# Placing the encoder-tile PE transposes between the matmuls of the following step, for the chunks after each chunk of the second encoder run

A Trainium2 kernel in raw Bass, reviewed for correctness before it was run.

## The reference

~~~python
import numpy as np
import jax
import jax.numpy as jnp
def _softmax(x, axis=-1):
    return jax.nn.softmax(x, axis=axis)
def _gelu(x):
    return jax.nn.gelu(x, approximate=True)
def _silu(x):
    return jax.nn.silu(x)
def _sigmoid(x):
    return jax.nn.sigmoid(x)
def _layernorm(x, axis=-1, eps=1e-05):
    m = jnp.mean(x, axis=axis, keepdims=True)
    v = jnp.var(x, axis=axis, keepdims=True)
    return (x - m) / jnp.sqrt(v + eps)
def _scatter_add(tgt, idx, src, axis=0):
    return tgt.at[idx].add(src)
def _segment_sum(src, seg, n):
    return jax.ops.segment_sum(src, seg, n)
kernel_name = 'mk_rec_standalone_d1_rec_r8_7edb0b'
def setup_inputs(seed: int=0):
    np.random.seed(seed)
    _w = jnp.asarray
    def _rec_inputs():
        import jax
        import jax.numpy as jnp
        _rk = jax.random.key(seed)
        r_x = -0.000520686 + 1.00062 * jax.random.normal(jax.random.fold_in(_rk, 1), (512, 2, 1024), jnp.float32)
        return r_x
    r_x = _rec_inputs()
    def _L0_rec_setup():
        import jax, jax.numpy as jnp
        import numpy as np
        B, L, D, F = (1024, 2, 1024, 4096)
        key = jax.random.key(seed)
        k1, k2, k3 = jax.random.split(key, 3)
        scale = 1.0 / np.sqrt(D)
        x = jax.random.normal(k1, (B, L, D), dtype=jnp.float32)
        W_enc = jax.random.normal(k2, (L, D, F), dtype=jnp.float32) * scale
        b_enc = jnp.zeros((F,), dtype=jnp.float32)
        W_dec = jax.random.normal(k3, (L, F, D), dtype=jnp.float32) * scale
        b_dec = jnp.zeros((L, D), dtype=jnp.float32)
        return {'x': x, 'W_enc': W_enc, 'b_enc': b_enc, 'W_dec': W_dec, 'b_dec': b_dec}
    _L0_rec_all = _L0_rec_setup()
    _L0_rec_in = {k: v for k, v in _L0_rec_all.items() if k in ('W_enc', 'b_enc', 'W_dec', 'b_dec')}
    del _L0_rec_all
    return {'r_x': r_x, 'L0_rec_W_enc': _L0_rec_in['W_enc'], 'L0_rec_b_enc': _L0_rec_in['b_enc'], 'L0_rec_W_dec': _L0_rec_in['W_dec'], 'L0_rec_b_dec': _L0_rec_in['b_dec']}
def reference(r_x, L0_rec_W_enc, L0_rec_b_enc, L0_rec_W_dec, L0_rec_b_dec):
    import jax
    import jax.numpy as jnp
    def _L0_rec_ref(x, W_enc, b_enc, W_dec, b_dec):
        import jax, jax.numpy as jnp
        import numpy as np
        B, L, D, F = (1024, 2, 1024, 4096)
        f = jax.nn.relu(jnp.einsum('bld,ldf->bf', x, W_enc) + b_enc)
        x_hat = jnp.einsum('bf,lfd->bld', f, W_dec) + b_dec
        return x_hat
    y = _L0_rec_ref(r_x, L0_rec_W_enc, L0_rec_b_enc, L0_rec_W_dec, L0_rec_b_dec)
    return y
_drawn_inputs = setup_inputs
def setup_inputs(seed=0):
    import zlib
    import numpy as np
    out = dict(_drawn_inputs(seed))
    spreads = {'L0_rec_b_enc': (0.0, 0.1), 'L0_rec_b_dec': (0.0, 0.1)}
    factors = {}
    for name, (base, spread) in spreads.items():
        noise = np.random.default_rng([zlib.crc32(name.encode()), seed]).standard_normal(out[name].shape)
        drawn = base * np.exp(spread * noise) if base else spread * noise
        out[name] = jnp.asarray(drawn.astype(out[name].dtype))
    for name, factor in factors.items():
        out[name] = (out[name] * factor).astype(out[name].dtype)
    return out
~~~

## The kernel before

This version passed the check below.

~~~python
from contextlib import ExitStack
import concourse.bass as bass
from concourse import mybir
def autoencoder_kernel(nc, xT, w_enc, b_enc, w_dec, b_dec, outT):
    F32 = mybir.dt.float32
    F32R = mybir.dt.float32r
    ACT = mybir.ActivationFunctionType
    ALU = mybir.AluOpType
    P = 128
    K, B = xT.shape
    LAYERS, F, D = w_dec.shape
    HB = B // 2
    C = 512
    PAIRS = 8
    RAW = 4
    WARM = 12
    assert LAYERS == 2 and K == 2 * PAIRS * P and B == 512 and D == 2 * C and F == 8 * C
    RUNS = [("enc1", True, [0, 1, 2, 3], 0), ("enc2", False, [0, 1, 2, 3], 0), ("dec1", False, [0, 1], 0),
            ("dec2", True, [0, 1], 0), ("dec3", True, [1, 0], PAIRS), ("dec4", False, [1, 0], PAIRS)]
    CHUNKS = [(r, kind, four, c, base) for r, (kind, four, cs, base) in enumerate(RUNS) for c in cs]
    UNBROKEN = 11
    EMPTIED = [0 if n == UNBROKEN else 1 for n in range(len(CHUNKS))]
    STEPS = len(CHUNKS) * PAIRS
    RUN_FIRST = [PAIRS * next(n for n, ch in enumerate(CHUNKS) if ch[0] == r) for r in range(len(RUNS))]
    RUN_LAST = [PAIRS * max(n for n, ch in enumerate(CHUNKS) if ch[0] == r) for r in range(len(RUNS))]
    FOUR = [CHUNKS[s // PAIRS][2] for s in range(STEPS)]
    BLOCKS = []
    for s in range(STEPS):
        before = BLOCKS[-1][1] if s else 0
        BLOCKS.append((before + 2, before + (4 if FOUR[s] else 3)))
    COPIES = {"enc1": 3, "enc2": 0, "dec1": 3, "dec2": 2, "dec3": 2, "dec4": 0}
    SUMS = {"enc1": 3, "enc2": 4, "dec1": 0, "dec2": 2, "dec3": 2, "dec4": 4}
    FOLDS = {"enc1": 0, "enc2": 0, "dec1": 0, "dec2": 5, "dec3": 5, "dec4": 0}
    FOLDED = [16 * sum(FOLDS[ch[1]] * e for ch, e in zip(CHUNKS[:n], EMPTIED))
              for n in range(len(CHUNKS) + 1)]
    COPIED = [sum(COPIES[ch[1]] * e for ch, e in zip(CHUNKS[:n], EMPTIED)) for n in range(len(CHUNKS) + 1)]
    SUMMED = [sum(SUMS[ch[1]] * e for ch, e in zip(CHUNKS[:n], EMPTIED)) for n in range(len(CHUNKS) + 1)]
    FREES = {"enc1": [(True, 1), (True, 2), (True, 3), (False, 1)],
             "enc2": [(False, 2), (False, 3), (False, 4)],
             "dec4": [(False, 2), (False, 3), (False, 4)],
             "dec1": [(True, 1), (True, 2), (True, 3)],
             "dec2": [(True, 1), (True, 2), (False, 1), (False, 2)],
             "dec3": [(True, 1), (True, 2), (False, 1), (False, 2)]}
    def by_dma(s):
        return 4 <= s < PAIRS
    def dve_sums_of(s):
        if by_dma(s):
            return 2
        return 3 if FOUR[s] else 1
    W_SUMS = [0]
    for s in range(STEPS):
        W_SUMS.append(W_SUMS[-1] + dve_sums_of(s))
    TILE_STEP = [1, 2, 3, 4, 5, 5, 6, 6]
    TILED = [n for n, ch in enumerate(CHUNKS)
             if n and (CHUNKS[n - 1][1] == "enc2" or CHUNKS[n - 1][1] == "dec4")]
    def form_step(r, i):
        return i - 1 if r == 0 else RUN_LAST[r - 1] + 2 + (11 * i + 3) // 7
    FORMS_AT = {}
    for r in range(len(RUNS)):
        for i in range(PAIRS):
            FORMS_AT.setdefault(form_step(r, i), []).append((r, i))
    w_enc = w_enc.rearrange("l d f -> (l d) f").rearrange("(i p h) f -> i h p f", h=2, p=P)
    x_pairs = xT.rearrange("(i p h) b -> p i h b", h=2, p=P)
    with ExitStack() as ctx:
        def sbuf(name, shape, dt=F32):
            return ctx.enter_context(nc.sbuf_tensor(name, shape, dt))
        def sem(name):
            return ctx.enter_context(nc.semaphore(name))
        place = sbuf("place", [P, 76, HB])
        forms = sbuf("forms", [P, PAIRS, 2, 4, HB], F32R)
        w_raw = sbuf("w_raw", [P, RAW, 4 * C])
        w_split = sbuf("w_split", [P, 2, 2, 2, 2 * C], F32R)
        s_sum = sbuf("s_sum", [P, 2, HB])
        ident = sbuf("ident", [P, P])
        zeros = sbuf("zeros", [P, C], mybir.dt.bfloat16)
        b_enc_sb = sbuf("b_enc_sb", [P, F // P])
        b_dec_sb = sbuf("b_dec_sb", [P, LAYERS * D // P])
        sums = ctx.enter_context(nc.psum_tensor("sums", [P, 8, C], F32))
        w_loaded = [sem(f"w_loaded{s}") for s in range(RAW)]
        w_summed = [sem(f"w_summed{s}") for s in range(RAW)]
        x_loaded = [sem(f"x_loaded{i}") for i in range(PAIRS + 1)]
        piece_loaded = [sem(f"piece_loaded{i}") for i in range(3)]
        begun_hi = sem("begun_hi")
        begun_lo = sem("begun_lo")
        bias_loaded = sem("bias_loaded")
        zeros_set = sem("zeros_set")
        ident_set = sem("ident_set")
        w_sums_done = sem("w_sums_done")
        hi_done = sem("hi_done")
        lo_done = sem("lo_done")
        form_begun = sem("form_begun")
        form_summed = sem("form_summed")
        form_hi = sem("form_hi")
        form_lo = sem("form_lo")
        multiplied = sem("multiplied")
        copied = sem("copied")
        summed = sem("summed")
        folded = sem("folded")
        transposed = sem("transposed")
        tile_out = sem("tile_out")
        tail_out = [sem("tail_out_act"), sem("tail_out_dve")]
        stored = sem("stored")
        T_PLACE = 72
        X_PLACE = [56, 60, 64, 68, 0, 4, T_PLACE, 48]
        X_AGAIN = 0
        def pair_place(r, i):
            if r < 2:
                return (X_AGAIN if r == 1 and i == PAIRS - 1 else X_PLACE[i]), 2
            q = i + RUNS[r][3]
            return (q // 4) * 16 + (q % 4) * 2, 8
        def whole(block):
            return place[:, block:block + 4, :].rearrange("p (m h) b -> p m (h b)", m=2)
        def out_place(n):
            _, kind, _, c, _ = CHUNKS[n]
            if kind in ("enc1", "enc2"):
                a, b = 8 * (1 + 2 * c), 8 * (2 + 2 * c)
                return a, b, a + 4, b + 4
            if c == 0:
                return 64, T_PLACE, 20, 68
            return 0, 8, 12, 4
        V_PLACE, U2, U3 = 16, 24, 28
        OUT_PLACE = 32
        TAIL_BANK = [6, 7, 0, 1, 2, 3, 6, 7]
        def w_pos(s, p, n=1):
            return w_raw[:, s % RAW, p * C:(p + n) * C]
        def split(s, q, part):
            n = 2 if q == 0 or FOUR[s] else 1
            return w_split[:, s % 2, q, part, 0:n * C]
        def banks(p):
            return sums[:, 2 * p:2 * p + 2, :]
        def form_counts(r, i):
            return r * PAIRS + i + 1
        block = ctx.enter_context(nc.Block())
        def store_tile(queue, e, t):
            row = e * D + t * P
            src = OUT_PLACE + e * 16 + 2 * t
            queue.dma_start(outT[row:row + P, :], place[:, src:src + 2, :]).then_inc(stored, 16)
        @block.sync
        def _(sp):
            def load_w(s):
                _, kind, four, c, base = CHUNKS[s // PAIRS]
                i = s % PAIRS + base
                if kind in ("enc1", "enc2"):
                    cols = slice(c * 2 * C, (c + 1) * 2 * C)
                    top, low = w_enc[i, 0, :, cols], w_enc[i, 1, :, cols]
                else:
                    row = (i // 4) * 8 * P + (i % 4) * P
                    top, low = w_dec[c, row:row + P, :], w_dec[c, row + 4 * P:row + 5 * P, :]
                if s >= RAW:
                    sp.wait_ge(lo_done, 2 * (s - RAW + 1))
                if four:
                    sp.dma_start(w_pos(s, 0, 2), top).then_inc(w_loaded[s % RAW], 16)
                    sp.dma_start(w_pos(s, 2, 2), low).then_inc(w_loaded[s % RAW], 16)
                else:
                    sp.dma_start(w_pos(s, 0), top[:, C:2 * C]).then_inc(w_loaded[s % RAW], 16)
                    sp.dma_start(w_pos(s, 1, 2), low).then_inc(w_loaded[s % RAW], 16)
            def load_x(i, block, loaded):
                sp.dma_start(whole(block), x_pairs[:, i, :, :]).then_inc(loaded, 16)
            def store(e):
                for t in range(8):
                    if e == 1:
                        sp.wait_ge(tile_out, 32 + t + 1)
                    else:
                        sp.wait_ge(tail_out[t % 2], t // 2 + (1 if t < 4 else 3))
                    if e == 1 or t not in (4, 6):
                        store_tile(sp, e, t)
            first_x = whole(X_PLACE[0])
            sp.dma_start(first_x[:, 0, :], x_pairs[:, 0, 0, :]).then_inc(piece_loaded[0], 16)
            sp.dma_start(w_pos(0, 0), w_enc[0, 0, :, 0:C]).then_inc(piece_loaded[1], 16)
            sp.dma_start(first_x[:, 1, :], x_pairs[:, 0, 1, :]).then_inc(x_loaded[0], 16)
            sp.dma_start(w_pos(0, 1), w_enc[0, 0, :, C:2 * C]).then_inc(piece_loaded[2], 16)
            sp.dma_start(w_pos(0, 3), w_enc[0, 1, :, C:2 * C]).then_inc(w_loaded[0], 16)
            sp.dma_start(w_pos(0, 2), w_enc[0, 1, :, 0:C]).then_inc(w_loaded[0], 16)
            for s in range(1, RAW):
                load_x(s, X_PLACE[s], x_loaded[s])
                load_w(s)
            sp.dma_start(b_enc_sb[:], b_enc).then_inc(bias_loaded, 16)
            sp.dma_start(b_dec_sb[:], b_dec).then_inc(bias_loaded, 16)
            for s in range(RAW, PAIRS):
                load_x(s, X_PLACE[s], x_loaded[s])
                load_w(s)
            again = form_step(1, 4) + RAW
            for s in range(PAIRS, STEPS):
                load_w(s)
                if s == again:
                    sp.wait_ge(form_lo, form_counts(1, 4))
                    load_x(PAIRS - 1, X_AGAIN, x_loaded[PAIRS])
            store(1)
            store(0)
            sp.wait_ge(stored, 16 * 16)
        @block.gpsimd
        def _(pool):
            nc.gpsimd.memset(ident[:], 0.0).then_inc(ident_set, 1)
            pool.wait_ge(ident_set, 1)
            nc.gpsimd.affine_select(out=ident[:], in_=ident[:], compare_op=ALU.not_equal, fill=1.0,
                                    base=0, pattern=[[-1, P]], channel_multiplier=1).then_inc(ident_set, 1)
            for s in range(PAIRS):
                if by_dma(s):
                    pool.wait_ge(w_loaded[s % RAW], 32 * (s // RAW + 1))
                    pool.dma_start(w_pos(s, 1), w_pos(s, 0),
                                   accum_op=ALU.add).then_inc(w_summed[s % RAW], 16)
            def fold(dst, src):
                pool.dma_start(whole(dst), whole(src), accum_op=ALU.add).then_inc(folded, 16)
            for n, (_, kind, _, _, _) in enumerate(CHUNKS):
                if not FOLDS[kind] or not EMPTIED[n]:
                    continue
                y11, y12, y21, y22 = out_place(n)
                pool.wait_ge(copied, COPIED[n + 1])
                fold(y11, U2)
                pool.wait_ge(summed, SUMMED[n + 1])
                fold(U3, V_PLACE)
                fold(y21, V_PLACE)
                pool.wait_ge(folded, FOLDED[n] + 48)
                fold(y12, U3)
                fold(y22, U3)
        @block.scalar
        def _(act):
            def hi(s, q):
                act.wait_ge(w_loaded[s % RAW], 32 * (s // RAW + 1))
                if by_dma(s):
                    act.wait_ge(w_summed[s % RAW], 16)
                if q or not by_dma(s):
                    act.wait_ge(w_sums_done, W_SUMS[s + 1])
                if s >= 2:
                    act.wait_ge(multiplied, BLOCKS[s - 2][q])
                n = 2 if q == 0 or FOUR[s] else 1
                nc.scalar.copy(split(s, q, 0), w_pos(s, 2 * q, n)).then_inc(hi_done, 1)
            def form_his(r, i):
                at, kh = pair_place(r, i)
                if r < 2:
                    act.wait_ge(x_loaded[PAIRS if r == 1 and i == PAIRS - 1 else i], 16)
                else:
                    act.wait_ge(tile_out, 16 if r < 4 else 32)
                if r > 0:
                    act.wait_ge(multiplied, BLOCKS[RUN_LAST[r - 1] + i][1])
                if RUNS[r][1]:
                    nc.scalar.copy(forms[:, i, 0, 0:3:2, :],
                                   place[:, at:at + kh + 2:kh + 1, :]).then_inc(form_hi, 1)
                    act.wait_ge(form_summed, form_counts(r, i))
                    nc.scalar.copy(forms[:, i, 0, 1:4:2, :], s_sum[:]).then_inc(form_hi, 1)
                else:
                    nc.scalar.copy(forms[:, i, 0, 1, :], place[:, at + kh, :]).then_inc(form_hi, 1)
                    act.wait_ge(form_summed, form_counts(r, i))
                    nc.scalar.copy(forms[:, i, 0, 0:3:2, :], s_sum[:]).then_inc(form_hi, 1)
            def copy_out(n, k):
                kind = CHUNKS[n][1]
                y11, y12, y21, y22 = out_place(n)
                if kind == "enc1":
                    dst, p = [(y11, 0), (y12, 1), (y21, 2)][k]
                    if n >= 2:
                        act.wait_ge(form_lo, form_counts(0, 7) if n == 2 else form_counts(1, 3))
                elif kind == "dec1":
                    dst, p = [(y22, 0), (y11, 1), (y12, 2)][k]
                    if n == 8:
                        act.wait_ge(transposed, 32)
                    else:
                        act.wait_ge(form_lo, form_counts(3, 3))
                else:
                    dst, p = [(U2, 0), (U3, 1)][k]
                    act.wait_ge(form_lo, form_counts(3, PAIRS - 1))
                    act.wait_ge(summed, SUMMED[n])
                    act.wait_ge(folded, FOLDED[n])
                act.wait_ge(multiplied, BLOCKS[n * PAIRS + PAIRS - 1][0] - 2 + p + 1)
                negative = kind != "enc1" and dst in (y22, U3)
                nc.scalar.activation(whole(dst), banks(p), ACT.Copy,
                                     scale=-1.0 if negative else 1.0).then_inc(copied, 1)
            def tile(t):
                c, j = t // 8, t % 8
                act.wait_ge(transposed, t + 1)
                src = sums[:, 6 + t % 2, :]
                if c < 4:
                    if t == 0:
                        act.wait_ge(bias_loaded, 32)
                        act.wait_ge(form_lo, form_counts(1, PAIRS - 1))
                    at = 16 * c + 2 * j
                    col = c * 8 + j
                    nc.scalar.activation(place[:, at:at + 2, :], src, ACT.Relu,
                                         bias=b_enc_sb[:, col:col + 1]).then_inc(tile_out, 1)
                else:
                    if t == 32:
                        act.wait_ge(form_lo, form_counts(5, PAIRS - 1))
                    at = OUT_PLACE + 16 + 2 * j
                    col = D // P + j
                    nc.scalar.activation(place[:, at:at + 2, :], src, ACT.Identity,
                                         bias=b_dec_sb[:, col:col + 1]).then_inc(tile_out, 1)
            at, kh = pair_place(0, 0)
            act.wait_ge(piece_loaded[0], 16)
            nc.scalar.copy(forms[:, 0, 0, 0, :], place[:, at, :]).then_inc(begun_hi, 1)
            act.wait_ge(piece_loaded[1], 16)
            nc.scalar.copy(split(0, 0, 0)[:, 0:C], w_pos(0, 0)).then_inc(begun_hi, 1)
            act.wait_ge(x_loaded[0], 16)
            nc.scalar.copy(forms[:, 0, 0, 2, :], place[:, at + kh + 1, :]).then_inc(form_hi, 1)
            act.wait_ge(form_summed, 1)
            nc.scalar.copy(forms[:, 0, 0, 1:4:2, :], s_sum[:]).then_inc(form_hi, 1)
            act.wait_ge(w_sums_done, 1)
            nc.scalar.copy(split(0, 0, 0)[:, C:2 * C], w_pos(0, 1)).then_inc(hi_done, 1)
            for s in range(STEPS):
                n, k = s // PAIRS, s % PAIRS
                if s:
                    hi(s, 0)
                emptied = n > 0 and EMPTIED[n - 1]
                if emptied and k == 1 and COPIES[CHUNKS[n - 1][1]] > 2:
                    copy_out(n - 1, 2)
                hi(s, 1)
                if emptied and k == 0 and COPIES[CHUNKS[n - 1][1]] > 1:
                    copy_out(n - 1, 0)
                    copy_out(n - 1, 1)
                for r, i in FORMS_AT.get(s, ()):
                    form_his(r, i)
                for m in TILED:
                    for j in range(8):
                        if s == m * PAIRS + TILE_STEP[j] + 2:
                            tile(TILED.index(m) * 8 + j)
            for j in range(8):
                if TILE_STEP[j] + 2 >= PAIRS:
                    tile(32 + j)
            def last_tile(j, half, ready):
                act.wait_ge(transposed, 40 + ready)
                b = slice(0, 2) if half is None else slice(half, half + 1)
                at = OUT_PLACE + 2 * j
                src = sums[:, TAIL_BANK[j], :].rearrange("p (h b) -> p h b", h=2)
                nc.scalar.activation(place[:, at + b.start:at + b.stop, :], src[:, b, :], ACT.Identity,
                                     bias=b_dec_sb[:, j:j + 1]).then_inc(tail_out[0], 1)
            last_tile(0, None, 1)
            last_tile(2, None, 3)
            last_tile(4, 1, 5)
            last_tile(6, 1, 7)
            last_tile(4, 0, 9)
            last_tile(6, 0, 11)
            act.wait_ge(tail_out[0], 5)
            store_tile(act, 0, 4)
            act.wait_ge(tail_out[0], 6)
            store_tile(act, 0, 6)
        @block.vector
        def _(dve):
            def add(out, a, b, op=ALU.add):
                return nc.vector.tensor_tensor(out, a, b, op)
            def w_sums(s):
                first = W_SUMS[s]
                dve.wait_ge(w_loaded[s % RAW], 32 * (s // RAW + 1))
                if by_dma(s):
                    dve.wait_ge(w_summed[s % RAW], 16)
                else:
                    dst, src = (1, 0) if FOUR[s] else (0, 2)
                    add(w_pos(s, dst), w_pos(s, dst), w_pos(s, src)).then_inc(w_sums_done, 1)
                    if not FOUR[s]:
                        return
                    first += 1
                    dve.wait_ge(w_sums_done, first)
                add(w_pos(s, 3), w_pos(s, 3), w_pos(s, 1)).then_inc(w_sums_done, 1)
                dve.wait_ge(w_sums_done, first + 1)
                add(w_pos(s, 2), w_pos(s, 2), w_pos(s, 3)).then_inc(w_sums_done, 1)
            def lo(s, q):
                dve.wait_ge(hi_done, 2 * s + q + 1)
                n = 2 if q == 0 or FOUR[s] else 1
                add(split(s, q, 1), w_pos(s, 2 * q, n), split(s, q, 0).bitcast(F32),
                    ALU.subtract).then_inc(lo_done, 1)
            def form_sums(r, i):
                at, kh = pair_place(r, i)
                if r < 2:
                    dve.wait_ge(x_loaded[PAIRS if r == 1 and i == PAIRS - 1 else i], 16)
                else:
                    dve.wait_ge(tile_out, 16 if r < 4 else 32)
                if r or i:
                    dve.wait_ge(form_lo, form_counts(r, i) - 1)
                if RUNS[r][1]:
                    add(s_sum[:, 0, :], place[:, at + kh + 1, :], place[:, at + 1, :],
                        ALU.subtract).then_inc(form_begun, 1)
                    dve.wait_ge(form_begun, form_counts(r, i))
                    add(s_sum[:, 1, :], s_sum[:, 0, :], place[:, at, :]).then_inc(form_summed, 1)
                else:
                    add(s_sum[:], place[:, at:at + kh + 1:kh, :], place[:, at + 1:at + kh + 2:kh, :],
                        ALU.subtract).then_inc(form_begun, 1)
                    dve.wait_ge(form_begun, form_counts(r, i))
                    add(s_sum[:, 1, :], s_sum[:, 1, :], s_sum[:, 0, :],
                        ALU.subtract).then_inc(form_summed, 1)
            def form_lo_direct(r, i):
                at, kh = pair_place(r, i)
                dve.wait_ge(form_hi, 2 * form_counts(r, i) - 1)
                if RUNS[r][1]:
                    add(forms[:, i, 1, 0:3:2, :], place[:, at:at + kh + 2:kh + 1, :],
                        forms[:, i, 0, 0:3:2, :].bitcast(F32), ALU.subtract)
                else:
                    add(forms[:, i, 1, 1, :], place[:, at + kh, :],
                        forms[:, i, 0, 1, :].bitcast(F32), ALU.subtract)
            def form_lo_sums(r, i):
                dve.wait_ge(form_hi, 2 * form_counts(r, i))
                which = slice(1, 4, 2) if RUNS[r][1] else slice(0, 3, 2)
                dve.wait_ge(form_summed, form_counts(r, i))
                add(forms[:, i, 1, which, :], s_sum[:], forms[:, i, 0, which, :].bitcast(F32),
                    ALU.subtract).then_inc(form_lo, 1)
            def take_out(n, k):
                kind = CHUNKS[n][1]
                y11, y12, y21, y22 = (whole(at) for at in out_place(n))
                u2, v = whole(U2), whole(V_PLACE)
                ready = BLOCKS[n * PAIRS + PAIRS - 1][0] - 2
                before = SUMMED[n]
                sub = ALU.subtract
                if k == 1 and before:
                    dve.wait_ge(summed, before)
                if kind == "enc1":
                    dve.wait_ge(copied, COPIED[n] + k)
                    if k == 1:
                        dve.wait_ge(multiplied, ready + 4)
                        op = add(y22, banks(3), y11, sub)
                    elif k == 2:
                        dve.wait_ge(summed, before + 1)
                        op = add(y12, y22, y12, sub)
                    else:
                        op = add(y21, y21, y22, sub)
                elif kind in ("enc2", "dec4"):
                    if n < len(CHUNKS) - 1:
                        dve.wait_ge(multiplied, ready + (1 if k <= 2 else k - 1))
                    else:
                        dve.wait_ge(multiplied, BLOCKS[STEPS - 3][1] + 2 * (1 if k <= 2 else k - 1))
                    if kind == "dec4":
                        dve.wait_ge(folded, FOLDED[n])
                    if k == 1:
                        op = add(y22, y12 if kind == "enc2" else y22, banks(0), sub)
                    elif k == 2 and kind == "enc2":
                        op = add(y21, y21, banks(0))
                    elif k == 2:
                        op = add(y21, banks(0), y21, sub)
                    elif k == 3:
                        op = add(y11, y11, banks(1))
                    else:
                        op = add(y12, y12, banks(2))
                else:
                    first = kind == "dec2" or n == UNBROKEN + 1
                    if k == 1:
                        dve.wait_ge(copied, COPIED[n])
                        dve.wait_ge(folded, FOLDED[n])
                        dve.wait_ge(multiplied, ready + 3)
                        op = add(y21, y22 if first else y21, banks(2), sub)
                    else:
                        dve.wait_ge(copied, COPIED[n + 1])
                        dve.wait_ge(multiplied, ready + 4)
                        op = add(v, banks(3), u2, sub)
                op.then_inc(summed, 1)
            nc.vector.memset(zeros[:], 0.0).then_inc(zeros_set, 1)
            at, kh = pair_place(0, 0)
            dve.wait_ge(begun_hi, 1)
            add(forms[:, 0, 1, 0, :], place[:, at, :], forms[:, 0, 0, 0, :].bitcast(F32),
                ALU.subtract).then_inc(begun_lo, 1)
            dve.wait_ge(begun_hi, 2)
            add(split(0, 0, 1)[:, 0:C], w_pos(0, 0), split(0, 0, 0)[:, 0:C].bitcast(F32),
                ALU.subtract).then_inc(begun_lo, 1)
            form_sums(0, 0)
            dve.wait_ge(piece_loaded[2], 16)
            add(w_pos(0, 1), w_pos(0, 1), w_pos(0, 0)).then_inc(w_sums_done, 1)
            dve.wait_ge(form_hi, 1)
            add(forms[:, 0, 1, 2, :], place[:, at + kh + 1, :], forms[:, 0, 0, 2, :].bitcast(F32),
                ALU.subtract)
            form_lo_sums(0, 0)
            dve.wait_ge(hi_done, 1)
            add(split(0, 0, 1)[:, C:2 * C], w_pos(0, 1), split(0, 0, 0)[:, C:2 * C].bitcast(F32),
                ALU.subtract).then_inc(lo_done, 1)
            dve.wait_ge(w_loaded[0], 32)
            dve.wait_ge(w_sums_done, 1)
            add(w_pos(0, 3), w_pos(0, 3), w_pos(0, 1)).then_inc(w_sums_done, 1)
            dve.wait_ge(w_sums_done, 2)
            add(w_pos(0, 2), w_pos(0, 2), w_pos(0, 3)).then_inc(w_sums_done, 1)
            for s in range(STEPS):
                n, k = s // PAIRS, s % PAIRS
                kind = CHUNKS[n - 1][1] if n and EMPTIED[n - 1] else None
                if k == 1 and kind in ("enc2", "dec4"):
                    for m in range(1, 5):
                        take_out(n - 1, m)
                if k == 1 and kind in ("dec2", "dec3"):
                    take_out(n - 1, 1)
                for r, i in FORMS_AT.get(s, ()):
                    form_sums(r, i)
                late = s < PAIRS or k == 1 and kind in ("dec2", "dec3")
                if s + 1 < STEPS and not late:
                    w_sums(s + 1)
                if s:
                    lo(s, 0)
                if k == 1 and kind in ("dec2", "dec3"):
                    take_out(n - 1, 2)
                if k == 1 and kind == "enc1":
                    take_out(n - 1, 1)
                lo(s, 1)
                if late:
                    w_sums(s + 1)
                for r, i in FORMS_AT.get(s, ()):
                    form_lo_direct(r, i)
                    form_lo_sums(r, i)
                if k == 1 and kind == "enc1":
                    take_out(n - 1, 2)
                    take_out(n - 1, 3)
            def last_tile(j, half, ready):
                dve.wait_ge(transposed, 40 + ready)
                b = slice(0, 2) if half is None else slice(half, half + 1)
                at = OUT_PLACE + 2 * j
                src = sums[:, TAIL_BANK[j], :].rearrange("p (h b) -> p h b", h=2)
                nc.vector.tensor_scalar(place[:, at + b.start:at + b.stop, :], src[:, b, :],
                                        b_dec_sb[:, j:j + 1], None, ALU.add).then_inc(tail_out[1], 1)
            def last_sum(m):
                dve.wait_ge(multiplied, BLOCKS[STEPS - 3][1] + 5 + m)
                y12 = whole(out_place(len(CHUNKS) - 1)[1])[:, m, :]
                add(y12, y12, sums[:, 4 + m, :]).then_inc(summed, 1)
            for m in range(1, 4):
                take_out(len(CHUNKS) - 1, m)
            last_sum(0)
            last_tile(1, None, 2)
            last_tile(3, None, 4)
            last_tile(5, 1, 6)
            last_tile(7, 1, 8)
            last_sum(1)
            last_tile(5, 0, 10)
            last_tile(7, 0, 12)
        @block.tensor
        def _(pe):
            def multiply(s, products, rows=(0, 1), signal=True):
                n, k = s // PAIRS, s % PAIRS
                r, kind, four, c, _ = CHUNKS[n]
                if n * PAIRS == RUN_FIRST[r] and s > 0:
                    pe.wait_ge(form_lo, form_counts(r, k))
                for p in products:
                    q = p // 2
                    if s == 0 and p == 0:
                        pe.wait_ge(begun_lo, 2)
                    elif s == 0 and p == 1:
                        pe.wait_ge(form_lo, 1)
                        pe.wait_ge(lo_done, 1)
                    elif p % 2 == 0:
                        pe.wait_ge(hi_done, 2 * s + q + 1)
                        pe.wait_ge(lo_done, 2 * s + q + 1)
                    begins = k == 0 and n != UNBROKEN + 1
                    if begins and n > 0:
                        old = FREES[CHUNKS[n - 1][1]]
                        if p < len(old):
                            copy, number = old[p]
                            if copy:
                                pe.wait_ge(copied, COPIED[n - 1] + number)
                            else:
                                pe.wait_ge(summed, SUMMED[n - 1] + number)
                        elif kind == "dec2":
                            pe.wait_ge(tile_out, 32)
                    cols = slice((p % 2) * C, (p % 2 + 1) * C)
                    w_hi, w_lo = split(s, q, 0)[:, cols], split(s, q, 1)[:, cols]
                    for m in rows:
                        out = sums[:, 2 * p + m, :]
                        v_hi = forms[:, k, 0, p, m * P:(m + 1) * P]
                        v_lo = forms[:, k, 1, p, m * P:(m + 1) * P]
                        nc.tensor.matmul(out, v_hi, w_hi, start=k == 0 and n != UNBROKEN + 1, stop=False)
                        nc.tensor.matmul(out, v_lo, w_hi, start=False, stop=False)
                        last = nc.tensor.matmul(out, v_hi, w_lo, start=False,
                                                stop=k == PAIRS - 1 and n != UNBROKEN)
                    if signal:
                        last.then_inc(multiplied, 1)
            def transpose(n, j, bank, blocks=(0, 1, 2, 3), signal=True):
                y11, y12, y21, y22 = out_place(n)
                top, low = (y11, y21) if j < 4 else (y12, y22)
                for b in blocks:
                    at = (top if b < 2 else low) + (b % 2) * 2 + (j % 4) // 2
                    src = place[:, at, (j % 2) * P:(j % 2 + 1) * P]
                    last = nc.tensor.transpose(sums[:, bank, b * P:(b + 1) * P], src, ident[:])
                if signal:
                    last.then_inc(transposed, 1)
            pe.wait_ge(zeros_set, 1)
            for _ in range(WARM):
                nc.tensor.matmul(sums[:, 7, :], zeros[:, 0:P], zeros[:], start=True, stop=True)
            for s in range(STEPS):
                n, k = s // PAIRS, s % PAIRS
                if s < STEPS - 2:
                    multiply(s, range(4 if FOUR[s] else 3))
                elif s == STEPS - 2:
                    multiply(s, [0])
                    multiply(s + 1, [0])
                if n in TILED:
                    for j in range(8):
                        if TILE_STEP[j] == k:
                            t = TILED.index(n) * 8 + j
                            if t == 0:
                                pe.wait_ge(ident_set, 2)
                            if j == 0:
                                pe.wait_ge(summed, SUMMED[n])
                            if t >= 2:
                                pe.wait_ge(tile_out, t - 1)
                            transpose(n - 1, j, 6 + t % 2)
            n = len(CHUNKS) - 1
            multiply(STEPS - 2, [1])
            multiply(STEPS - 1, [1])
            multiply(STEPS - 2, [2], rows=[0], signal=False)
            multiply(STEPS - 1, [2], rows=[0])
            multiply(STEPS - 2, [2], rows=[1], signal=False)
            pe.wait_ge(summed, SUMMED[n] + 3)
            for j in range(4):
                if j < 2:
                    pe.wait_ge(tile_out, 38 + j + 1)
                transpose(n, j, TAIL_BANK[j])
            for j in range(4, 8):
                if j >= 6:
                    pe.wait_ge(tail_out[j % 2], 1)
                transpose(n, j, TAIL_BANK[j], blocks=[2, 3])
            multiply(STEPS - 1, [2], rows=[1])
            pe.wait_ge(summed, SUMMED[n] + 4)
            for j in range(4, 8):
                pe.wait_ge(tail_out[j % 2], j // 2 + 1)
                transpose(n, j, TAIL_BANK[j], blocks=[0], signal=False)
            pe.wait_ge(summed, SUMMED[n] + 5)
            for j in range(4, 8):
                transpose(n, j, TAIL_BANK[j], blocks=[1])
def kernel(r_x, L0_rec_W_enc, L0_rec_b_enc, L0_rec_W_dec, L0_rec_b_dec):
    import numpy as np
    import concourse.bacc as bacc
    from concourse.bass_utils import run_bass_kernel_spmd
    x, w_enc, b_enc, w_dec, b_dec = (np.asarray(a) for a in (
        r_x, L0_rec_W_enc, L0_rec_b_enc, L0_rec_W_dec, L0_rec_b_dec))
    batch, layers, width = x.shape
    arrays = {
        "xT": np.ascontiguousarray(x.reshape(batch, layers * width).T),
        "w_enc": np.ascontiguousarray(w_enc),
        "b_enc": np.ascontiguousarray(b_enc.reshape(-1, 128).T),
        "w_dec": np.ascontiguousarray(w_dec),
        "b_dec": np.ascontiguousarray(b_dec.reshape(-1, 128).T),
    }
    nc = bacc.Bacc("TRN2", target_bir_lowering=False, num_devices=1)
    args = [nc.dram_tensor(name, a.shape, mybir.dt.from_np(a.dtype), kind="ExternalInput").ap()
            for name, a in arrays.items()]
    out = nc.dram_tensor("outT", (layers * width, batch), mybir.dt.float32, kind="ExternalOutput").ap()
    autoencoder_kernel(nc, *args, out)
    result = run_bass_kernel_spmd(nc, [arrays], core_ids=[0])
    outT = result.results[0]["outT"]
    return np.ascontiguousarray(outT.T).reshape(batch, layers, width)
~~~

## The change

The 128-column transposes that turn each finished encoder chunk into feature tiles used to run as a burst of four after a whole PE step. They are now spread one at a time between the three split-precision matmuls of the next step's products, so that PE work of two kinds alternates instead of coming in lumps. `multiply` takes a list of tiles and calls `transpose_block` at two points per product row. The new helper carries the waits at a tile's first block and the signal at its last. The final decoder chunk keeps its transposes after the step, because its tail has its own order.

~~~diff
--- before.py
+++ after.py
@@ -510,9 +510,10 @@
             last_tile(5, 0, 10)
             last_tile(7, 0, 12)
         @block.tensor
         def _(pe):
-            def multiply(s, products, rows=(0, 1), signal=True):
+            def multiply(s, products, rows=(0, 1), signal=True, tiles=()):
+                done = 0
                 n, k = s // PAIRS, s % PAIRS
                 r, kind, four, c, _ = CHUNKS[n]
                 if n * PAIRS == RUN_FIRST[r] and s > 0:
                     pe.wait_ge(form_lo, form_counts(r, k))
@@ -543,13 +544,29 @@
                         out = sums[:, 2 * p + m, :]
                         v_hi = forms[:, k, 0, p, m * P:(m + 1) * P]
                         v_lo = forms[:, k, 1, p, m * P:(m + 1) * P]
                         nc.tensor.matmul(out, v_hi, w_hi, start=k == 0 and n != UNBROKEN + 1, stop=False)
+                        if done < 4 * len(tiles):
+                            transpose_block(n - 1, tiles[done // 4], done % 4)
+                            done += 1
                         nc.tensor.matmul(out, v_lo, w_hi, start=False, stop=False)
+                        if done < 4 * len(tiles):
+                            transpose_block(n - 1, tiles[done // 4], done % 4)
+                            done += 1
                         last = nc.tensor.matmul(out, v_hi, w_lo, start=False,
                                                 stop=k == PAIRS - 1 and n != UNBROKEN)
                     if signal:
                         last.then_inc(multiplied, 1)
+            def transpose_block(n, j, b):
+                t = TILED.index(n + 1) * 8 + j
+                if b == 0:
+                    if t == 0:
+                        pe.wait_ge(ident_set, 2)
+                    if j == 0:
+                        pe.wait_ge(summed, SUMMED[n + 1])
+                    if t >= 2:
+                        pe.wait_ge(tile_out, t - 1)
+                transpose(n, j, 6 + t % 2, [b], b == 3)
             def transpose(n, j, bank, blocks=(0, 1, 2, 3), signal=True):
                 y11, y12, y21, y22 = out_place(n)
                 top, low = (y11, y21) if j < 4 else (y12, y22)
                 for b in blocks:
@@ -562,24 +579,20 @@
             for _ in range(WARM):
                 nc.tensor.matmul(sums[:, 7, :], zeros[:, 0:P], zeros[:], start=True, stop=True)
             for s in range(STEPS):
                 n, k = s // PAIRS, s % PAIRS
+                woven = n in TILED and n < len(CHUNKS) - 1
                 if s < STEPS - 2:
-                    multiply(s, range(4 if FOUR[s] else 3))
+                    multiply(s, range(4 if FOUR[s] else 3),
+                             tiles=[j for j in range(8) if woven and TILE_STEP[j] + 1 == k])
                 elif s == STEPS - 2:
                     multiply(s, [0])
                     multiply(s + 1, [0])
-                if n in TILED:
+                if n in TILED and not woven:
                     for j in range(8):
                         if TILE_STEP[j] == k:
-                            t = TILED.index(n) * 8 + j
-                            if t == 0:
-                                pe.wait_ge(ident_set, 2)
-                            if j == 0:
-                                pe.wait_ge(summed, SUMMED[n])
-                            if t >= 2:
-                                pe.wait_ge(tile_out, t - 1)
-                            transpose(n - 1, j, 6 + t % 2)
+                            for b in range(4):
+                                transpose_block(n - 1, j, b)
             n = len(CHUNKS) - 1
             multiply(STEPS - 2, [1])
             multiply(STEPS - 1, [1])
             multiply(STEPS - 2, [2], rows=[0], signal=False)
~~~

## The check

The check is the build for the chip, then a run in the instruction-level simulator with its race detector on. The run must end, and the outputs must be finite and agree with the reference within bounds. The ways it can end:

A. it passes
B. a data race: two accesses to the same memory (SBUF, PSUM or DRAM) that nothing orders, a PSUM bank conflict among them
C. a semaphore race: a wait that different increments can meet, or an increment or clear that is not ordered with a wait and can change what the wait sees
D. deadlock or hang: instructions wait on each other for ever, whether the build finds the cycle, the simulator stops, or the run times out
E. NaN or inf turns up in an output or on the way
F. wrong values: finite, but they differ from the reference by more than the check allows
G. a read of memory that was never written or still holds another tile's data, or an access out of bounds
H. the build refuses the kernel: no space, an operand or instruction that the hardware rules do not allow, or a check of the builder such as low-precision accumulation
I. the chip stops the program with an error

## The review, before the run

**Coverage.** `TILED` is [5, 6, 7, 8, 15], and `woven` holds for 5 to 8. `TILE_STEP[j] + 1 == k` gives k=2:[0], 3:[1], 4:[2], 5:[3], 6:[4,5], 7:[6,7], so all eight tiles are issued. Chunks 5 to 8 have three products (enc2, and dec1 for 8). Each step therefore has 3×2×2 = 12 slots against at most 8 blocks, and no block is dropped. Tile one fills product 0 and tile two fills product 1.

**Helper indices.** `transpose_block(n - 1, ...)` computes `TILED.index(n + 1)` and `SUMMED[n + 1]` on the shifted n. These equal the old `TILED.index(n)` and `SUMMED[n]`. `b == 3` signals `transposed` once per tile, so its total is unchanged.

**PSUM banks and written bits.** Woven products write banks 0 to 5; transposes write banks 6 and 7. By the Trainium skill's PSUM page, a starting matmul clears bits only in its own bank, so the open sums survive. Transposes already ran inside open groups at step boundaries. Weaving starts at k=2, so no `start` matmul is involved. Banks 6 and 7 were last used by enc1's product 3. The `summed` wait at j=0 of chunk 5 covers DVE's read of them.

**Bank reuse.** Tile t waits `tile_out >= t - 1`, so tile t-2, which used the same bank, has been read out. ACT meanwhile reads only the other bank. Chunk 9 does not touch 6 or 7. Chunk 10's fourth product waits `tile_out, 32`.

**Deadlock, the place that deserves the least trust.** Tile j is now transposed in PE step TS[j]+1, and ACT reads it at step TS[j]+2. PE's wait needs tile j-2, which ACT finishes at TS[j-2]+2. For j=2..7 that gives ACT steps 3, 4, 5, 6, 7, 7 against PE steps 4, 5, 6, 6, 7, 7.

The tight cases are j=5, 6 and 7, where both engines are in the same step. ACT issues `hi(s, 0)` and `hi(s, 1)` before `tile`. Those wait only for `multiplied` of step s-2, w_sums and loads. The tile read at ACT step s needs PE step s-1, which needs only ACT and DVE work up to s-1. DVE's `lo` and `form_sums` do not wait on the current PE step. No cycle closes.

For j=0 and 1 the awaited tiles are read at the next chunk's k=0, well before k=2 and 3.

**Chunk 8 into 9.** ACT's `copy_out(8, 0)` at s=72 waits `transposed, 32` before it runs tiles 30 and 31. Transposing those needs only tiles 28 and 29, read at s=71. The wait is met in PE step 71. `form_lo` for (2,7) comes from DVE step 69, so step 71 is not starved.

**Races on `place`.** For encoder c, transposes j<4 read blocks 16c+8..15 and j>=4 read 16c+16..23. Tiles j<4 write 16c..16c+7 and j>=4 write 16c+8..15. `tile(4)` waits its own transpose, which follows all of j<4 in PE order, so nothing is overwritten early. dec1's copies into 64..75 overlap encoder c=3's y12 and y22, and are held by the explicit `transposed, 32`. No reader or writer of these blocks relies on `multiplied` implying a transpose.

**Other semaphores.** `multiplied` still increments once per product, so `BLOCKS` and the `hi` reuse waits hold. `tile_out`, `summed` and `transposed` each keep a single incrementing engine. The `ident_set` wait precedes the first transpose.

**Chunk 15.** The loop over b calls the same four transposes with the same waits and one signal. At `STEPS - 2` (k=6), tiles 6 and 7 follow the two `[0]` products as before.

**Build and numerics.** Shapes, dtypes and operands are unchanged. The late definition of `transpose_block` resolves at call time. Matmul order within each bank is the same, so sums are identical.

A 0.93, B 0.02, C 0.01, D 0.02, E 0.003, F 0.01, G 0.002, H 0.004, I 0.001

Forecast: A

## The result

The version passed the check. It also gave the right result on a Trainium2 chip.

## An earlier try

An earlier version of this change deadlocked:

~~~text
DeadlockException: Deadlock detected!
simulate(): machine quiescent with 21 timeline(s) still parked — deadlock:
  core 0 I-1948: parked on SemWait { wait: SyncWait { sync_type: semaphore, id: 136, ant_name: Some("transposed"), wait_mode: sem_ge_imm, wait_value: Some(49), wait_reg: None }, receive_overhead_ns: 8 }
  core 0 I-1950: parked on DeviceAcquire { device: Engine { engine: Activation, component: WAIT_STAGE }, role: OTHER, parts: DeviceParts { mask: 65535, mode: 0 } }
  core 0 I-1952: parked on DeviceAcquire { device: Engine { engine: Activation, component: WAIT_STAGE }, role: OTHER, parts: DeviceParts { mask: 65535, mode: 0 } }
  core 0 I-3589: parked on SemWait { wait: SyncWait { sync_type: semaphore, id: 136, ant_name: Some("transposed"), wait_mode: sem_ge_imm, wait_value: Some(48), wait_reg: None }, receive_overhead_ns: 7 }
  core 0 I-3591: parked on DeviceAcquire { device: Engine { engine: DVE, component: WAIT_STAGE }, role: OTHER, parts: DeviceParts { mask: 65535, mode: 0 } }
  core 0 I-3593: parked on DeviceAcquire { device: Engine { engine: DVE, component: WAIT_STAGE }, role: OTHER, parts: DeviceParts { mask: 65535, mode: 0 } }
[cut]
~~~

From that version to this one:

~~~diff
--- before.py
+++ after.py
@@ -580,12 +580,18 @@
                 nc.tensor.matmul(sums[:, 7, :], zeros[:, 0:P], zeros[:], start=True, stop=True)
             for s in range(STEPS):
                 n, k = s // PAIRS, s % PAIRS
-                tiles = [j for j in range(8) if n in TILED and TILE_STEP[j] == k]
+                woven = n in TILED and n < len(CHUNKS) - 1
                 if s < STEPS - 2:
-                    multiply(s, range(4 if FOUR[s] else 3), tiles=tiles)
+                    multiply(s, range(4 if FOUR[s] else 3),
+                             tiles=[j for j in range(8) if woven and TILE_STEP[j] + 1 == k])
                 elif s == STEPS - 2:
-                    multiply(s, [0], tiles=tiles)
+                    multiply(s, [0])
                     multiply(s + 1, [0])
+                if n in TILED and not woven:
+                    for j in range(8):
+                        if TILE_STEP[j] == k:
+                            for b in range(4):
+                                transpose_block(n - 1, j, b)
             n = len(CHUNKS) - 1
             multiply(STEPS - 2, [1])
             multiply(STEPS - 1, [1])
~~~

## Which parts matter

Each of these was run through the same check:

- the change without its part at lines 571 to 581 (from `if n in TILED:`) of the kernel before: failed with a data race ("PsumBankConflict: PSUM bank conflict (core 0): Activation READ(sums) and the earlier PE WRITE(sums) both use PSUM bank 6, partitions 0-31, and nothing orders them: the earlier instruction is PE instruction #973 and engine Activation is only synchronized with PE instructions through #964. Two engines may not access one 2048-byte PSUM bank within the same 32-partition quadrant at the same time, reads included and whether or not their bytes overlap (here partitions 0-127 on PE and 0-127 on Activation): the bank is one single-ported RAM per partition and the")

## Why

**One transpose per tile, with every block given a slot.** In chunks 5 to 8 each step has three products, two rows and two insertion points, so `multiply` offers 12 slots. The list `TILE_STEP[j] + 1 == k` asks for at most two tiles, which is 8 blocks. All four blocks of every listed tile are issued, and `b == 3` raises `transposed` once per tile.

The guard `if done < 4 * len(tiles)` does nothing when slots run out. A list that is too long loses blocks and their signal in silence.

**What the earlier try decides.** It wove every chunk in `TILED`, chunk 15 included, and called `multiply(s, [0], tiles=tiles)` at `STEPS - 2`. There k is 6, so tiles 6 and 7 are listed and need 8 blocks. One product with two rows gives 4 slots. Tile 7 of that chunk (t = 39) is never transposed, and 39 signals reach the tail instead of 40.

The tail then adds one signal each for j = 0 to 7, so `transposed` stands at 47. In code order, after one more `multiply` and a wait on `summed`, PE waits `tail_out[j % 2], j // 2 + 1`. For j = 7 that is `tail_out[1]` at 4, and this wait precedes the transposes of `blocks=[1]` that carry the remaining signals.

DVE's fourth tail increment comes from `last_tile(7, 1, 8)`, which waits for 40 + 8 = 48. The tool shows a wait at 48. ACT has gone on to `last_tile(4, 0, 9)`, which waits for 49, as shown. So DVE waits for a signal that PE lacks, and PE waits for DVE. PE's own parked line is cut from the text and its place comes from the code.

By the same count, `tile(39)` would have had its wait for 40 met by tail tile 0 and read old contents of bank 7. The deadlock hid that, and no run shows it.

The fix leaves chunk 15 unwoven: `if n in TILED and not woven:` issues all four blocks of each tile after the step, as before.

**Banks 6 and 7.** Two waits, in `tile` and `transpose_block`, guard the encoder tiles between PE and ACT there from one tile to the next. `tile` waits `transposed, t + 1` before it reads. PE waits `tile_out, t - 1` at block 0 before it writes the bank again.

The run without lines 571 to 581 shows how exact this is. The old burst then stays beside the woven blocks, so each tile of chunks 5 to 8 is transposed and counted twice. ACT's wait is met by an earlier signal than the last write to its bank. The detector reports an unordered ACT read and PE write in bank 6. Which tile those instructions belong to is not counted out here.

**Open sums.** Matmul groups of three-product chunks use banks 0 to 5. The Trainium skill's PSUM page says a starting matmul clears written bits only in its own bank, so transposes in 6 and 7 leave the partial sums alone. The matmul order within each bank is unchanged.

**No cycle from the later step.** The tightest waits are j = 5, 6 and 7, where PE waits for a tile that ACT reads in the step of the same number. That read needs PE only through the step before, so it can go on. For chunk 8, ACT's `transposed, 32` at s = 72 is met in PE step 71. That step needs tiles 28 and 29, which ACT reads at s = 71.

**Not settled.** The fix also moved the weaving one step later. The earlier try reached the tail, so chunks 5 to 8 did not hang with weaving in step `TILE_STEP[j]`. Whether that placement passes once chunk 15 is excluded was not run. Any gain in speed was not run either.

## On a chip

This version gave the right result on a Trainium2 chip, so the usual doubt left by a simulator pass is smaller here. The Trainium skill's PSUM page says colliding accesses raise an error and colliding reads mostly return wrong data, and that written bits persist from earlier kernels; repeated chip runs under other timings or starting states are not shown. Whether the alternation saves time on the chip also rests on nothing shown.

## The review in hindsight

The forecast was right. The deciding step was the count under coverage: "12 slots against at most 8 blocks, and no block is dropped". That is the quantity the earlier try got wrong at `STEPS - 2`, with 4 slots for 8 blocks.

The review also confirmed that chunk 15 keeps its four transposes after the step with one signal per tile. The statement that `b == 3` signals once per tile covers what the left-out run broke by counting tiles twice.

There is one real gap in the deadlock argument. It says ACT issues `hi(s, 0)` and `hi(s, 1)` before `tile`, and lists their waits. In the same trip `form_his(r, i)` also runs before `tile`, and it waits `multiplied, BLOCKS[RUN_LAST[r - 1] + i][1]`, `form_summed` and, for run 2, `tile_out` at 16.

For run 2 the forms fall at steps 58 to 69 and wait on PE steps 56 to 63, always at least two steps back. Its `tile_out` wait is met by tiles that ACT reads by s = 56. The conclusion stands, but those waits were not quoted.

## What to carry to other kernels

When work is threaded into another loop's slots, count slots against items at every call, above all at calls with fewer products or rows: a guard that stops quietly drops the rest along with its semaphore signal. When work moves, check that the old copy is gone. A tile done twice raises its count early, so a wait on that count no longer covers the last write to the bank, as the left-out run shows. A shortfall of one signal can surface far away, so count the signals the code really issues before the point where the signalling engine stands, and compare that count with the lowest parked wait value.
